# A change to a kernel

A Trainium2 kernel in Tile for eight cores. Each change is traced through the code before it is run; then its result is given, and at the end why.

## The inputs

From the reference program:

~~~python
kernel_name = 'mk_cond_resid_d2_seqx_r4_3ade89'
~~~

The reference program's inputs, by name, type and shape, before any split over the cores:

~~~text
x: bfloat16 [128, 64, 1024]
cond_128: bfloat16 [128, 128]
fside_S_0: bfloat16 [64]
L0_cond_weight: bfloat16 [64, 16, 9]
L0_cond_c_weight: bfloat16 [64, 128]
L1_cond_W0: bfloat16 [128, 128]
L1_cond_b0: bfloat16 [128]
L1_cond_W1: bfloat16 [128, 128]
L1_cond_b1: bfloat16 [128]
L1_cond_W2: bfloat16 [128, 8]
L1_cond_b2: bfloat16 [8]
L1_cond_weight: bfloat16 [8, 64, 64, 1]
L1_cond_bias_k: bfloat16 [8, 64]
~~~

## The kernel

This version passes the check below.

~~~python
import numpy as np
from concourse import mybir, bass
from concourse.libnrt import PhysicalAddress, get_dma_mask_from_physical, logical_to_physical_core_id
BF = mybir.dt.bfloat16
F32 = mybir.dt.float32
ALU = mybir.AluOpType
ACTF = mybir.ActivationFunctionType
NP = 8
GROUPS = [(0, 1), (1, 2), (2, 4), (4, 8)]
def input_shard_spec():
    m = ("core_a", "core_b", "hbm")
    return {"x": (m, None, None), "cond_128": (m, None)}
def _phys(lg, arm):
    return logical_to_physical_core_id(lg, arm.node_id_4, trn_type="TRN2")
def _nbits(m):
    return bin(m).count("1")
def _store_order():
    items = []
    for i in range(NP):
        t = 8.0 + 2.9 * i
        items.append((t, 0, i))
        for r in range(1, 4):
            items.append((t + 2.5, r, i))
        for r in range(4, 8):
            items.append((max(t + 3.0, 8.0 + 2.0 + 5.0 * (i + 1)), r, i))
    return [(r, i) for _, r, i in sorted(items)]
def kernel(tc, ins, outs):
    nc = tc.nc
    out = outs[0]
    x = ins["x"]
    with (
        tc.sbuf_pool(name="const", bufs=1) as cp,
        tc.sbuf_pool(name="work", bufs=3) as wp,
        tc.psum_pool(name="pprep", bufs=2) as pprep,
        tc.psum_pool(name="pconv", bufs=4) as pconv,
        tc.psum_pool(name="pout", bufs=2) as pout,
    ):
        recv = [cp.tile([128, 7, 1024], BF, name=f"recv{i}") for i in range(NP)]
        res = [cp.tile([128, 1024], BF, name=f"res{i}") for i in range(NP)]
        xg = [cp.tile([128, 2 * (b - a), 1032], BF, name=f"xg{a}") for a, b in GROUPS]
        xt = [xg[g][:, 2 * (i - a) : 2 * (i - a) + 2] for i in range(NP) for g, (a, b) in enumerate(GROUPS) if a <= i < b]
        with tc.manual_schedule():
            _compute(tc, nc, ins, x, cp, wp, pprep, pconv, pout, res, xg, xt)
        pid = nc.sync.partition_id()
        with tc.collective(replica_groups=[list(range(8))], shared_outs=[r[:] for r in recv], sems=2 * NP) as cc:
            for arm in tc.SwitchCoreId([mybir.EngineType.Pool]):
                lgc = arm.logical
                r = lgc % 8
                dst = _phys(lgc - r, arm)
                pa = PhysicalAddress.from_phys(dst)
                if r != 0:
                    mask = get_dma_mask_from_physical(arm.pa.phys, dst)
                    for i in range(NP):
                        cc.remote_dma(
                            recv[i][:, r - 1], res[i][:], remote_sem=cc.sems[2 * i + (r >= 4)], pid=pa.pnc,
                            routing_id=pa.rid, dma_engine_mask=mask,
                        )
                else:
                    cc.wait_entry_barrier(synchronizes=[q[:] for q in recv])
                    for i in range(NP):
                        for cls, rr in ((0, range(1, 4)), (1, range(4, 8))):
                            n = sum(_nbits(get_dma_mask_from_physical(_phys(lgc + q, arm), arm.pa.phys)) for q in rr)
                            cc.wait_inc(cc.sems[2 * i + cls], n, acquire=[recv[i][:, rr[0] - 1 : rr[-1]]])
        with tc.If(pid == 0):
            for r, i in _store_order():
                b = (r * NP + i) * 2
                src = res[i][:] if r == 0 else recv[i][:, r - 1]
                dst = out[b : b + 2].rearrange("b c l -> (b c) l")
                cuts = (0, 512, 1024) if r == 0 and i == 0 else (0, 1024)
                for u, v in zip(cuts, cuts[1:]):
                    nc.sync.dma_start(out=dst[:, u:v], in_=src[:, u:v])
def _compute(tc, nc, ins, x, cp, wp, pprep, pconv, pout, res, xg, xt):
    c_sb = cp.tile([16, 128], BF, name="c_sb")
    nc.sync.dma_start(out=c_sb[:], in_=ins["cond_128"][:, :])
    w0 = cp.tile([128, 128], BF, name="w0")
    nc.sync.dma_start(out=w0[:], in_=ins["L1_cond_W0"][:, :])
    rows = cp.tile([1, 392], BF, name="rows")
    b0r, b1r, b2r, fsr = rows[:, 0:128], rows[:, 128:256], rows[:, 256:264], rows[:, 264:328]
    nc.sync.dma_start(out=b0r, in_=ins["L1_cond_b0"][:].unsqueeze(0))
    w1 = cp.tile([128, 128], BF, name="w1")
    nc.sync.dma_start(out=w1[:], in_=ins["L1_cond_W1"][:, :])
    nc.sync.dma_start(out=b1r, in_=ins["L1_cond_b1"][:].unsqueeze(0))
    w2 = cp.tile([128, 8], BF, name="w2")
    nc.sync.dma_start(out=w2[:], in_=ins["L1_cond_W2"][:, :])
    nc.sync.dma_start(out=b2r, in_=ins["L1_cond_b2"][:].unsqueeze(0))
    def load_x(g):
        a, b = GROUPS[g]
        nc.sync.dma_start(out=xg[g][0:64, :, 4:1028], in_=x[2 * a : 2 * b].rearrange("b c l -> c b l"))
    load_x(0)
    warm = cp.tile([128, 128], BF, name="warm")
    nc.vector.memset(warm[:], 0.0)
    dmy = cp.tile([1, 8], F32, name="dmy")
    nc.vector.memset(dmy[:], 0.0)
    dmy2 = cp.tile([1, 8], F32, name="dmy2")
    nc.scalar.activation(dmy2[:], dmy[:], ACTF.Gelu)
    ones = cp.tile([1, 16], BF, name="ones")
    nc.vector.memset(ones[:], 1.0)
    ident = cp.tile([128, 128], BF, name="ident")
    nc.gpsimd.memset(ident[:], 0.0)
    nc.gpsimd.affine_select(
        out=ident[:], in_=ident[:], pattern=[[-1, 128]], compare_op=ALU.not_equal, fill=1.0, base=0, channel_multiplier=1
    )
    wc = cp.tile([64, 144], BF, name="wc")
    nc.gpsimd.dma_start(out=wc[:], in_=ins["L0_cond_weight"][:, :, :].rearrange("o c k -> o (c k)"))
    cw = cp.tile([64, 128], BF, name="cw")
    nc.sync.dma_start(out=cw[:], in_=ins["L0_cond_c_weight"][:, :])
    wk = cp.tile([128, 4, 64], BF, name="wk")
    nc.sync.dma_start(
        out=wk[:].rearrange("p a i -> p (a i)"),
        in_=ins["L1_cond_weight"][:, :, :, :].rearrange("k (oh ol) i u -> (k oh) (ol i u)", ol=4),
    )
    load_x(1)
    bkl = cp.tile([128, 4], BF, name="bkl")
    nc.gpsimd.dma_start(out=fsr, in_=ins["fside_S_0"][:].unsqueeze(0))
    nc.gpsimd.dma_start(out=bkl[:], in_=ins["L1_cond_bias_k"][:, :].rearrange("k (oh ol) -> (k oh) ol", ol=4))
    for g in range(2, len(GROUPS)):
        load_x(g)
    for g in range(len(GROUPS)):
        nc.vector.memset(xg[g][:, :, 0:4], 0.0)
        nc.vector.memset(xg[g][:, :, 1028:1032], 0.0)
    at = cp.tile([128, NP, 128], BF, name="at")
    nc.vector.memset(at[:], 0.0)
    gm = cp.tile([64, 4], BF, name="gm")
    m16 = cp.tile([128, 16], BF, name="m16")
    idh = cp.tile([128, 64], F32, name="idh")
    with nc.allow_low_precision("sums of zeros and a single one"):
        nc.vector.tensor_reduce(
            gm[:], ident[0:64, 0:64].rearrange("p (r c) -> p r c", r=4), axis=mybir.AxisListType.X, op=ALU.add
        )
        nc.vector.tensor_reduce(m16[:], ident[:].rearrange("p (k o) -> p o k", o=16), axis=mybir.AxisListType.X, op=ALU.add)
    nc.vector.tensor_tensor(idh[:], ident[:, 0:64], ident[:, 64:128], op=ALU.add)
    wcm = cp.tile([64, 4, 144], BF, name="wcm")
    wcv = wcm[:].rearrange("p r (c k) -> p k (r c)", k=9)
    def shift(i, eng, u=0, v=1031, ss=slice(0, 2)):
        eng.tensor_copy(xt[i][64:128, ss, u:v], xt[i][0:64, ss, u + 1 : v + 1])
    def ps(shape):
        return pprep.tile(shape, F32, tag="prep", name="prep")
    mm = nc.tensor.matmul
    wps = ps([128, 128])
    def warmup(n):
        for _ in range(n):
            mm(wps[:], lhsT=warm[:], rhs=warm[:], start=True, stop=True)
    cT_p = ps([128, 16])
    cT = cp.tile([128, 16], BF, name="cT")
    h_p = ps([128, 16])
    h1 = cp.tile([128, 16], BF, name="h1")
    h2_p = ps([128, 16])
    h2 = cp.tile([128, 16], BF, name="h2")
    lg = ps([16, 8])
    warmup(15)
    mm(cT_p[:], lhsT=c_sb[:], rhs=ident[0:16, 0:16], start=True, stop=True)
    nc.vector.tensor_copy(cT[:], cT_p[:])
    nc.vector.tensor_tensor(
        wcm[:], wc[:].unsqueeze(1).to_broadcast([64, 4, 144]), gm[:].unsqueeze(2).to_broadcast([64, 4, 144]), op=ALU.mult
    )
    warmup(3)
    mm(h_p[:], lhsT=w0[:], rhs=cT[:], start=True, stop=False)
    warmup(1)
    mm(h_p[:], lhsT=b0r, rhs=ones[:], start=False, stop=True)
    nc.scalar.activation(h1[:], h_p[:], ACTF.Gelu)
    warmup(4)
    mm(h2_p[:], lhsT=w1[:], rhs=h1[:], start=True, stop=False)
    warmup(1)
    mm(h2_p[:], lhsT=b1r, rhs=ones[:], start=False, stop=True)
    nc.scalar.activation(h2[:], h2_p[:], ACTF.Gelu)
    warmup(4)
    mm(lg[:], lhsT=h2[:], rhs=w2[:], start=True, stop=False)
    warmup(2)
    mm(lg[:], lhsT=ones[:], rhs=b2r, start=False, stop=True)
    warmup(5)
    lw_p = ps([128, 5, 64])
    for k in range(9):
        a, j = divmod(k, 2)
        o = lw_p[64 * j : 64 * j + 64, a]
        mm(o, lhsT=wcv[:, k], rhs=ident[0:64, 0:64], start=True, stop=(k != 4))
        if k == 4:
            mm(o, lhsT=ident[0:64, 0:64], rhs=ident[0:64, 0:64], start=False, stop=True)
    nm = cp.tile([16, 1], F32, name="nm")
    nc.vector.tensor_reduce(nm[:], lg[:], axis=mybir.AxisListType.X, op=ALU.max)
    d = cp.tile([16, 8], F32, name="d")
    nc.vector.tensor_scalar(d[:], lg[:], nm[:], None, op0=ALU.subtract)
    t = cp.tile([16, 8], F32, name="t")
    nc.scalar.activation(t[:], d[:], ACTF.Tanh, scale=0.5)
    lw = cp.tile([128, 5, 64], BF, name="lw")
    nc.scalar.copy(lw[:, 0:4], lw_p[:, 0:4])
    nc.scalar.copy(lw[0:64, 4], lw_p[0:64, 4])
    den = cp.tile([16, 8], F32, name="den")
    nc.vector.tensor_scalar(den[:], t[:], -1.0, 1.0, op0=ALU.mult, op1=ALU.add)
    rden = cp.tile([16, 8], F32, name="rden")
    nc.vector.reciprocal(rden[:], den[:])
    shift(0, nc.gpsimd, 0, 520, slice(1, 2))
    shift(0, nc.vector, 0, 520, slice(0, 1))
    e = cp.tile([16, 8], F32, name="e")
    se = cp.tile([16, 1], F32, name="se")
    nc.vector.scalar_tensor_tensor(e[:], t[:], 1.0, rden[:], op0=ALU.add, op1=ALU.mult, accum_out=se[:])
    rse = cp.tile([16, 1], F32, name="rse")
    nc.vector.reciprocal(rse[:], se[:])
    attr = cp.tile([16, 8, 16], BF, name="attr")
    nc.vector.tensor_scalar(attr[:], e[:].unsqueeze(2).to_broadcast([16, 8, 16]), rse[:], None, op0=ALU.mult)
    shift(0, nc.vector, 520, 1031)
    bkx = cp.tile([128, 16, 4], BF, name="bkx")
    nc.gpsimd.tensor_tensor(
        bkx[:], m16[:].unsqueeze(2).to_broadcast([128, 16, 4]), bkl[:].unsqueeze(1).to_broadcast([128, 16, 4]), op=ALU.mult
    )
    shift(1, nc.gpsimd)
    ys = [None] * NP
    def evac(eng, o, p, b):
        if eng == "a":
            nc.scalar.activation(o, p, ACTF.Identity, bias=b)
        else:
            nc.vector.tensor_scalar(o, p, b, None, op0=ALU.add)
    cpss = {}
    def conv_mm(i, u, v, taps=range(5)):
        if (i, u) not in cpss:
            cpss[i, u] = pconv.tile([128, 512], F32, name="cps")
        cps = cpss[i, u]
        for a in taps:
            kk = 128 if a < 4 else 64
            for s in range(2):
                mm(
                    cps[64 * s : 64 * s + 64, 0 : v - u], lhsT=lw[0:kk, a], rhs=xt[i][0:kk, s, u + 2 * a : v + 2 * a],
                    start=(a == 0), stop=(a == 4),
                )
    def conv_out(i, u, v, eng):
        if ys[i] is None:
            ys[i] = wp.tile([128, 1024], BF, name="y")
        evac(eng, ys[i][:, u:v], cpss[i, u][:, 0 : v - u], bias[:, i : i + 1])
    def stage2(i, u, v, eng):
        ops_ = pout.tile([128, 512], F32, name="ops")
        mm(ops_[:, 0 : v - u], lhsT=at[:, i], rhs=ys[i][:, u:v], start=True, stop=True)
        evac(eng, res[i][:, u:v], ops_[:, 0 : v - u], aggb[:, i : i + 1])
    conv_mm(0, 0, 256)
    cw_p = ps([128, 64])
    mm(cw_p[:], lhsT=cw[:], rhs=ident[0:64, 0:64], start=True, stop=True)
    cwT = cp.tile([128, 64], BF, name="cwT")
    nc.scalar.copy(cwT[:], cw_p[:])
    aT_p = ps([128, 16])
    mm(aT_p[:], lhsT=attr[:].rearrange("p k o -> p (k o)"), rhs=ident[0:16, 0:16], start=True, stop=True)
    R = cp.tile([128, 16, 16], BF, name="R")
    nc.vector.tensor_tensor(
        R[:], aT_p[:].unsqueeze(1).to_broadcast([128, 16, 16]), m16[:].unsqueeze(2).to_broadcast([128, 16, 16]), op=ALU.mult
    )
    attT = cp.tile([128, 16], BF, name="attT")
    nc.scalar.copy(attT[:], aT_p[:])
    conv_mm(0, 256, 512, (0, 1, 2))
    bi_p = ps([128, 8])
    cTs = cT[:].rearrange("p (a s) -> p s a", s=2)
    for s in range(2):
        o = bi_p[64 * s : 64 * s + 64]
        mm(o, lhsT=cwT[:], rhs=cTs[:, s], start=True, stop=False)
        mm(o, lhsT=fsr, rhs=ones[:, 0:8], start=False, stop=True)
    bias = cp.tile([128, 8], F32, name="bias")
    nc.scalar.copy(bias[:], bi_p[:])
    conv_out(0, 0, 256, "a")
    conv_mm(0, 256, 512, (3, 4))
    Rs = R[:].rearrange("p o (a s) -> p s o a", s=2)
    ag_p = ps([128, 4, 16, 8])
    for ol in range(4):
        for s in range(2):
            mm(ag_p[64 * s : 64 * s + 64, ol], lhsT=wk[:, ol], rhs=Rs[:, s], start=True, stop=True)
    ab_p = ps([128, 8])
    aTs = attT[:].rearrange("p (a s) -> p s a", s=2)
    for s in range(2):
        mm(ab_p[64 * s : 64 * s + 64], lhsT=bkx[:].rearrange("p a b -> p (a b)"), rhs=aTs[:, s], start=True, stop=True)
    aggb = cp.tile([128, 8], F32, name="aggb")
    def make_at(i):
        for s in range(2):
            q = slice(64 * s, 64 * s + 64)
            nc.vector.tensor_tensor(
                at[q, i, q].rearrange("p (h l) -> p l h", l=4), ag_p[q, :, :, i], idh[q].rearrange("p (h l) -> p l h", l=4), op=ALU.add
            )
    make_at(0)
    nc.scalar.copy(aggb[:], ab_p[:])
    conv_out(0, 256, 512, "v")
    conv_mm(0, 512, 768, (0, 1))
    stage2(0, 0, 256, "a")
    conv_mm(0, 512, 768, (2, 3, 4))
    stage2(0, 256, 512, "v")
    conv_mm(0, 768, 1024)
    conv_out(0, 512, 768, "a")
    conv_out(0, 768, 1024, "v")
    conv_mm(1, 0, 512)
    make_at(1)
    stage2(0, 512, 768, "a")
    stage2(0, 768, 1024, "v")
    conv_out(1, 0, 512, "a")
    for i in range(1, NP):
        if i + 1 < NP:
            shift(i + 1, nc.vector)
            make_at(i + 1)
        conv_mm(i, 512, 1024)
        conv_out(i, 512, 1024, "v")
        stage2(i, 0, 512, "a")
        if i + 1 < NP:
            conv_mm(i + 1, 0, 512)
            conv_out(i + 1, 0, 512, "a")
        stage2(i, 512, 1024, "v")
~~~

## The check

Each version is built for the chip and then run in the instruction-level simulator with its race detector on. The run must end, and the outputs must be finite and agree with the reference within bounds. A version can fail by a data race, a semaphore race, a deadlock, NaN or inf, wrong values, a read of memory that it has not written, or a refusal by the build. The simulator fills memory that was never written with NaN and refuses most reads of bytes that still belong to an earlier tile. Tile gives a tile its slot at its first write; tiles of one tag take their slots in the order in which the code first writes them, while other ready work may be reordered; a deadlock over slots is found when the kernel is built.

## Change 1, to the kernel above

~~~diff
--- before.py
+++ after.py
@@ -74,15 +74,15 @@
     nc.sync.dma_start(out=c_sb[:], in_=ins["cond_128"][:, :])
     w0 = cp.tile([128, 128], BF, name="w0")
     nc.sync.dma_start(out=w0[:], in_=ins["L1_cond_W0"][:, :])
-    rows = cp.tile([1, 392], BF, name="rows")
-    b0r, b1r, b2r, fsr = rows[:, 0:128], rows[:, 128:256], rows[:, 256:264], rows[:, 264:328]
-    nc.sync.dma_start(out=b0r, in_=ins["L1_cond_b0"][:].unsqueeze(0))
+    bc = cp.tile([128, 2], BF, name="bc")
+    rows = cp.tile([1, 72], BF, name="rows")
+    b2r, fsr = rows[:, 0:8], rows[:, 8:72]
+    nc.sync.dma_start(out=bc[:, 0:1], in_=ins["L1_cond_b0"][:].unsqueeze(1))
     w1 = cp.tile([128, 128], BF, name="w1")
     nc.sync.dma_start(out=w1[:], in_=ins["L1_cond_W1"][:, :])
-    nc.sync.dma_start(out=b1r, in_=ins["L1_cond_b1"][:].unsqueeze(0))
+    nc.sync.dma_start(out=bc[:, 1:2], in_=ins["L1_cond_b1"][:].unsqueeze(1))
     w2 = cp.tile([128, 8], BF, name="w2")
     nc.sync.dma_start(out=w2[:], in_=ins["L1_cond_W2"][:, :])
-    nc.sync.dma_start(out=b2r, in_=ins["L1_cond_b2"][:].unsqueeze(0))
     def load_x(g):
         a, b = GROUPS[g]
         nc.sync.dma_start(out=xg[g][0:64, :, 4:1028], in_=x[2 * a : 2 * b].rearrange("b c l -> c b l"))
@@ -95,11 +95,14 @@
     nc.scalar.activation(dmy2[:], dmy[:], ACTF.Gelu)
     ones = cp.tile([1, 16], BF, name="ones")
     nc.vector.memset(ones[:], 1.0)
+    half = cp.tile([16, 8], F32, name="half")
+    nc.vector.memset(half[:], 0.5)
     ident = cp.tile([128, 128], BF, name="ident")
     nc.gpsimd.memset(ident[:], 0.0)
     nc.gpsimd.affine_select(
         out=ident[:], in_=ident[:], pattern=[[-1, 128]], compare_op=ALU.not_equal, fill=1.0, base=0, channel_multiplier=1
     )
+    nc.gpsimd.dma_start(out=b2r, in_=ins["L1_cond_b2"][:].unsqueeze(0))
     wc = cp.tile([64, 144], BF, name="wc")
     nc.gpsimd.dma_start(out=wc[:], in_=ins["L0_cond_weight"][:, :, :].rearrange("o c k -> o (c k)"))
     cw = cp.tile([64, 128], BF, name="cw")
@@ -147,27 +150,31 @@
     h2_p = ps([128, 16])
     h2 = cp.tile([128, 16], BF, name="h2")
     lg = ps([16, 8])
+    def make_wcm(eng, r):
+        n = r.stop - r.start
+        eng.tensor_tensor(
+            wcm[:, r], wc[:].unsqueeze(1).to_broadcast([64, n, 144]), gm[:, r].unsqueeze(2).to_broadcast([64, n, 144]), op=ALU.mult
+        )
     warmup(15)
     mm(cT_p[:], lhsT=c_sb[:], rhs=ident[0:16, 0:16], start=True, stop=True)
     nc.vector.tensor_copy(cT[:], cT_p[:])
-    nc.vector.tensor_tensor(
-        wcm[:], wc[:].unsqueeze(1).to_broadcast([64, 4, 144]), gm[:].unsqueeze(2).to_broadcast([64, 4, 144]), op=ALU.mult
-    )
-    warmup(3)
-    mm(h_p[:], lhsT=w0[:], rhs=cT[:], start=True, stop=False)
-    warmup(1)
-    mm(h_p[:], lhsT=b0r, rhs=ones[:], start=False, stop=True)
-    nc.scalar.activation(h1[:], h_p[:], ACTF.Gelu)
     warmup(4)
-    mm(h2_p[:], lhsT=w1[:], rhs=h1[:], start=True, stop=False)
-    warmup(1)
-    mm(h2_p[:], lhsT=b1r, rhs=ones[:], start=False, stop=True)
-    nc.scalar.activation(h2[:], h2_p[:], ACTF.Gelu)
-    warmup(4)
+    mm(h_p[:], lhsT=w0[:], rhs=cT[:], start=True, stop=True)
+    nc.scalar.activation(h1[:], h_p[:], ACTF.Gelu, bias=bc[:, 0:1])
+    warmup(6)
+    mm(h2_p[:], lhsT=w1[:], rhs=h1[:], start=True, stop=True)
+    nc.scalar.activation(h2[:], h2_p[:], ACTF.Gelu, bias=bc[:, 1:2])
+    warmup(5)
     mm(lg[:], lhsT=h2[:], rhs=w2[:], start=True, stop=False)
-    warmup(2)
     mm(lg[:], lhsT=ones[:], rhs=b2r, start=False, stop=True)
-    warmup(5)
+    warmup(9)
+    nm = cp.tile([16, 1], F32, name="nm")
+    d = cp.tile([16, 8], F32, name="d")
+    nc.vector.tensor_tensor_reduce(d[:], lg[:], half[:], 1.0, -3.0e38, op0=ALU.mult, op1=ALU.max, accum_out=nm[:])
+    t = cp.tile([16, 8], F32, name="t")
+    nc.scalar.activation(t[:], lg[:], ACTF.Tanh, bias=nm[:], scale=-0.5)
+    make_wcm(nc.gpsimd, slice(2, 4))
+    make_wcm(nc.vector, slice(0, 2))
     lw_p = ps([128, 5, 64])
     for k in range(9):
         a, j = divmod(k, 2)
@@ -175,28 +182,22 @@
         mm(o, lhsT=wcv[:, k], rhs=ident[0:64, 0:64], start=True, stop=(k != 4))
         if k == 4:
             mm(o, lhsT=ident[0:64, 0:64], rhs=ident[0:64, 0:64], start=False, stop=True)
-    nm = cp.tile([16, 1], F32, name="nm")
-    nc.vector.tensor_reduce(nm[:], lg[:], axis=mybir.AxisListType.X, op=ALU.max)
-    d = cp.tile([16, 8], F32, name="d")
-    nc.vector.tensor_scalar(d[:], lg[:], nm[:], None, op0=ALU.subtract)
-    t = cp.tile([16, 8], F32, name="t")
-    nc.scalar.activation(t[:], d[:], ACTF.Tanh, scale=0.5)
     lw = cp.tile([128, 5, 64], BF, name="lw")
     nc.scalar.copy(lw[:, 0:4], lw_p[:, 0:4])
     nc.scalar.copy(lw[0:64, 4], lw_p[0:64, 4])
     den = cp.tile([16, 8], F32, name="den")
-    nc.vector.tensor_scalar(den[:], t[:], -1.0, 1.0, op0=ALU.mult, op1=ALU.add)
+    nc.vector.tensor_scalar(den[:], t[:], 1.0, None, op0=ALU.add)
     rden = cp.tile([16, 8], F32, name="rden")
     nc.vector.reciprocal(rden[:], den[:])
     shift(0, nc.gpsimd, 0, 520, slice(1, 2))
     shift(0, nc.vector, 0, 520, slice(0, 1))
-    e = cp.tile([16, 8], F32, name="e")
+    num = cp.tile([16, 8], F32, name="num")
     se = cp.tile([16, 1], F32, name="se")
-    nc.vector.scalar_tensor_tensor(e[:], t[:], 1.0, rden[:], op0=ALU.add, op1=ALU.mult, accum_out=se[:])
+    nc.vector.scalar_tensor_tensor(num[:], t[:], 1.0, rden[:], op0=ALU.subtract, op1=ALU.mult, accum_out=se[:])
     rse = cp.tile([16, 1], F32, name="rse")
     nc.vector.reciprocal(rse[:], se[:])
     attr = cp.tile([16, 8, 16], BF, name="attr")
-    nc.vector.tensor_scalar(attr[:], e[:].unsqueeze(2).to_broadcast([16, 8, 16]), rse[:], None, op0=ALU.mult)
+    nc.vector.tensor_scalar(attr[:], num[:].unsqueeze(2).to_broadcast([16, 8, 16]), rse[:], None, op0=ALU.mult)
     shift(0, nc.vector, 520, 1031)
     bkx = cp.tile([128, 16, 4], BF, name="bkx")
     nc.gpsimd.tensor_tensor(
@@ -229,20 +230,18 @@
         ops_ = pout.tile([128, 512], F32, name="ops")
         mm(ops_[:, 0 : v - u], lhsT=at[:, i], rhs=ys[i][:, u:v], start=True, stop=True)
         evac(eng, res[i][:, u:v], ops_[:, 0 : v - u], aggb[:, i : i + 1])
-    conv_mm(0, 0, 256)
     cw_p = ps([128, 64])
     mm(cw_p[:], lhsT=cw[:], rhs=ident[0:64, 0:64], start=True, stop=True)
     cwT = cp.tile([128, 64], BF, name="cwT")
     nc.scalar.copy(cwT[:], cw_p[:])
+    warmup(8)
+    conv_mm(0, 0, 256, (0, 1, 2))
     aT_p = ps([128, 16])
     mm(aT_p[:], lhsT=attr[:].rearrange("p k o -> p (k o)"), rhs=ident[0:16, 0:16], start=True, stop=True)
     R = cp.tile([128, 16, 16], BF, name="R")
     nc.vector.tensor_tensor(
         R[:], aT_p[:].unsqueeze(1).to_broadcast([128, 16, 16]), m16[:].unsqueeze(2).to_broadcast([128, 16, 16]), op=ALU.mult
     )
-    attT = cp.tile([128, 16], BF, name="attT")
-    nc.scalar.copy(attT[:], aT_p[:])
-    conv_mm(0, 256, 512, (0, 1, 2))
     bi_p = ps([128, 8])
     cTs = cT[:].rearrange("p (a s) -> p s a", s=2)
     for s in range(2):
@@ -251,8 +250,11 @@
         mm(o, lhsT=fsr, rhs=ones[:, 0:8], start=False, stop=True)
     bias = cp.tile([128, 8], F32, name="bias")
     nc.scalar.copy(bias[:], bi_p[:])
+    conv_mm(0, 0, 256, (3, 4))
+    attT = cp.tile([128, 16], BF, name="attT")
+    nc.scalar.copy(attT[:], aT_p[:])
+    conv_mm(0, 256, 512)
     conv_out(0, 0, 256, "a")
-    conv_mm(0, 256, 512, (3, 4))
     Rs = R[:].rearrange("p o (a s) -> p s o a", s=2)
     ag_p = ps([128, 4, 16, 8])
     for ol in range(4):
@@ -271,7 +273,7 @@
             )
     make_at(0)
     nc.scalar.copy(aggb[:], ab_p[:])
-    conv_out(0, 256, 512, "v")
+    conv_out(0, 256, 512, "a")
     conv_mm(0, 512, 768, (0, 1))
     stage2(0, 0, 256, "a")
     conv_mm(0, 512, 768, (2, 3, 4))
~~~

### Trace

1. The diff, hunk by hunk.
- Loads: `rows` shrinks from 392 to 72 columns. b0 and b1 become columns of a new `bc` [128, 2] BF.
- `half` [16, 8] F32 is added, and the b2 load moves to the gpsimd queue.
- MLP: the two K=1 bias matmuls go, and Gelu takes `bias=bc[...]`. Warmup counts change.
- Softmax: `tensor_tensor_reduce`, then Tanh reading `lg` with bias `nm` and scale -0.5. `wcm` is built in two halves by two engines.
- `den`, `num` and `attr` get new signs.
- `warmup(8)` is placed after `cwT`, so `wps` (tag "prep", 2 bufs) lives longer. The conv(0) pieces and the `attT` copy move.
- `conv_out(0, 256, 512)` goes from "v" to "a".

2. New load shapes. `ins["L1_cond_b0"][:].unsqueeze(1)` is [128, 1] and the target `bc[:, 0:1]` is [128, 1]; b1 goes to `bc[:, 1:2]`. Both columns are written before any Gelu reads them, under that name. `b2r` is columns 0:8 and `fsr` is 8:72, which is 64 wide, as `lhsT=fsr` needs for a 64-partition output. Does any reader still use `b0r` or `b1r`? Both matmuls naming them are deleted. `b2r` is written by the gpsimd DMA ahead of its matmul, and `fsr` keeps its own DMA. No unwritten byte is read. The two-byte runs are slow, but element-aligned.

3. Is a BF bias legal on ScalarE? The Trainium skill's page on activation tables says bias and scale work as per-partition SBUF pointers with bf16 or fp32 operands. It gives no explicit dtype rule for the pointer by itself, so a small builder risk remains. In value, Gelu(W.T c + b) is unchanged: the old bias matmul placed b0 on output partition m, and `bc` places b0[m] on partition m.

4. MLP accumulation. `h_p` and `h2_p` are now single matmuls with `start=True, stop=True`. `lg` keeps two matmuls, start then stop, with no other group in its bank. The warmups write `wps`, a separate tile and bank.

5. Softmax algebra. `nm` = max over 8 of lg*0.5*1.0, starting from -3.0e38, which is finite in fp32. Then t = tanh(-0.5*lg + nm) = tanh((max - lg)/2), in [0, 1]. `den` = t + 1, in [1, 2]. `num` = (t - 1)/(t + 1) = -exp(lg - max), since (1 - tanh(z))/(1 + tanh(z)) = exp(-2z). `se` sums `num`, giving minus the softmax denominator. At the maximum logit t = 0 and num = -1, so `se` is at most -1 and its reciprocal is finite. `attr` = num*rse, a negative times a negative, the right positive weight. The suspected sign fault closes at `op0=ALU.subtract` together with `rse[:]`.

6. Operands of the reduce: `lg` is PSUM, `half` SBUF, `d` and `nm` SBUF F32. The Trainium skill's PSUM page allows at most one PSUM tensor input for VectorE, and only `lg` is one. `d` is written and never read, which is harmless. `half` is memset earlier on the vector engine. Two engines read `lg`, but Tanh needs `nm`, so it follows the reduce and the bank reads cannot overlap.

7. `wcm` halves. With slice(2, 4), n = 2: `wcm[:, r]` is [64, 2, 144], `wc` broadcasts to [64, 2, 144], and `gm[:, r]` goes from [64, 2] to [64, 2, 144]. slice(0, 2) has the same shapes, and together they cover r = 0..3. GpSimd touches only SBUF. `gm` comes from the vector reduction, a tracked dependency. `wcv[:, k]` spans both halves, so the lw matmuls depend on both writers. No unordered access appears.

8. Prep slots, the main suspicion: does holding `wps` through `warmup(8)` close a cycle? First writes run wps, cT_p, h_p, h2_p, lg, lw_p, cw_p, aT_p, bi_p, ag_p, ab_p.
- wps takes slot 0. cT_p takes slot 1 and frees it at the `cT` copy. h_p, h2_p and lg follow in slot 1, each freed by its reader.
- lw_p needs lg released by the reduce and by Tanh. Neither depends on a lw matmul.
- cw_p is new to this squeeze: slot 0 is still wps, so it waits for the two `lw` copies on ScalarE. They depend only on lw matmuls already ahead on TensorE, and stand before the `cwT` copy on ScalarE.
- `warmup(8)` then writes wps, still live, and wps ends.
- aT_p and bi_p take the two slots, freed by the `cwT` copy and the last warmup, both earlier.

9. The later tiles. bi_p is released by the `bias` copy, and aT_p by `R` (vector) and `attT` (scalar). On ScalarE the order is cwT, bias, attT, conv_out(0,0,256). attT needs only the aT_p matmul, which precedes bi_p on TensorE. ag_p takes bi_p's slot or aT_p's, and ab_p the other; both releases depend only on earlier matmuls. ab_p needs `attT` anyway. ag_p is 4*16*8*4 = 2048 bytes, one bank. ag_p then holds its slot until make_at(7), and no further prep tile is wanted. No cycle.

10. Conv split. `conv_mm(0, 0, 256, (0, 1, 2))` gives start at a = 0, and `(3, 4)` gives stop at a = 4. All five taps run once on the same `cpss[0, 0]`. Between them only prep banks are written, so no other `start` clears its bits. s = 0 and s = 1 lie on separate quadrants. The piece 256..512 runs all taps in one call. `conv_out(0, 0, 256)` comes after tap 4 and after `bias`. pconv first-write order stays (0,0), (0,256), (0,512), (0,768), (1,0).

11. `conv_out(0, 256, 512, "a")` follows the `aggb` copy on ScalarE and precedes stage2(0, 0, 256, "a"). It needs `cpss[0, 256]`, finished earlier, and `bias`. stage2(0, 256, 512) reads `ys[0][:, 256:512]` afterwards. The aggb copy waits on ab_p matmuls already issued. A middle trip of the final loop (i = 3) and the last (i = 7) are untouched by the diff.

12. The collective section, semaphores and stores do not change, and `res` is still written in full: for i = 0 by four 256-wide pieces.

13. Weighing: no race, cycle or unwritten read was found, and the algebra returns the same weights. The riskiest access is cw_p's slot under the longer-lived `wps`, closed by `nc.scalar.copy(lw[0:64, 4], lw_p[0:64, 4])`, which waits on nothing later. What remains is builder acceptance of the bf16 bias and of the reduce form. The forecast is a pass.

Verdict before the run: it passes the check (chance of passing: 82 in 100).

### Result

The version passed the check.

## Why change 1 passed

A near version read memory that it had not written, or went out of bounds:

~~~text
concourse.bass_interp.WorkerFailure: Worker process crashed during simulation: 1 (exit code 1), 2 (exit code 1), 3 (exit code 1), 5 (exit code 1), 6 (exit code 1), 7 (exit code 1), 8 (exit code 1)
Worker 1 raised RuntimeError: Attempt to read data for sbuf tensor wcm_188 (id: 46) accessed memory that's uninitialized
(The other workers' errors are in this exception's `raised`, and on stderr.)
~~~

From that version to this one:

~~~diff
--- before.py
+++ after.py
@@ -169,4 +169,11 @@
     mm(lg[:], lhsT=ones[:], rhs=b2r, start=False, stop=True)
     warmup(9)
+    nm = cp.tile([16, 1], F32, name="nm")
+    d = cp.tile([16, 8], F32, name="d")
+    nc.vector.tensor_tensor_reduce(d[:], lg[:], half[:], 1.0, -3.0e38, op0=ALU.mult, op1=ALU.max, accum_out=nm[:])
+    t = cp.tile([16, 8], F32, name="t")
+    nc.scalar.activation(t[:], lg[:], ACTF.Tanh, bias=nm[:], scale=-0.5)
+    make_wcm(nc.gpsimd, slice(2, 4))
+    make_wcm(nc.vector, slice(0, 2))
     lw_p = ps([128, 5, 64])
     for k in range(9):
@@ -176,11 +183,4 @@
         if k == 4:
             mm(o, lhsT=ident[0:64, 0:64], rhs=ident[0:64, 0:64], start=False, stop=True)
-    nm = cp.tile([16, 1], F32, name="nm")
-    d = cp.tile([16, 8], F32, name="d")
-    nc.vector.tensor_tensor_reduce(d[:], lg[:], half[:], 1.0, -3.0e38, op0=ALU.mult, op1=ALU.max, accum_out=nm[:])
-    t = cp.tile([16, 8], F32, name="t")
-    nc.scalar.activation(t[:], lg[:], ACTF.Tanh, bias=nm[:], scale=-0.5)
-    make_wcm(nc.gpsimd, slice(2, 4))
-    make_wcm(nc.vector, slice(0, 2))
     lw = cp.tile([128, 5, 64], BF, name="lw")
     nc.scalar.copy(lw[:, 0:4], lw_p[:, 0:4])
~~~

Change 1 builds `wcm` in two pieces, on two engines, at a new point, which makes its place in the code the easiest thing to break. Its only readers are the nine matmuls with `lhsT=wcv[:, k]`, where `wcv` is a view of all four `r` slices.

In this version `make_wcm(nc.gpsimd, slice(2, 4))` and `make_wcm(nc.vector, slice(0, 2))` stand before the `for k in range(9)` loop. Together they cover r = 0 to 3, so each matmul follows both writers.

The near version has the same two calls after the loop. Its run stops with "sbuf tensor wcm_188 ... accessed memory that's uninitialized". The message names the tensor, not the instruction; the reader is likely the k = 0 matmul. The deciding rule comes from the message and the check's statement: reading unwritten memory, as a matmul does here through `lhsT=wcv[:, k]`, is refused. Dependencies are taken from accesses in the order the code makes them, so a write placed later is held behind the read and cannot feed it.

The moved block also carries the reduce and Tanh. They still follow the last `lg` matmul and release its `prep` slot for `lw_p`. What the near version would compute on a chip was not run.

The trace in hindsight. The forecast was right. Step 7 decided it: the slices cover r = 0..3 and the matmuls depend on both writers. It does not state that both `make_wcm` calls precede the `k` loop, which is what makes that dependency exist. Step 13 ranked the `cw_p` slot as riskiest and did not name `wcm`; the near version shows that `wcm` was the live danger. The slot sequence in step 8 recounts correctly.

The pass settles the doubts of steps 3 and 13 for this check: the bf16 Gelu bias and the `tensor_tensor_reduce` form were accepted. One item of step 1 is wrong, without effect on the forecast: `attr` gets no new sign, since its line only swaps `e[:]` for `num[:]` and its value stays positive, as step 5 finds.

To carry over. When a producer is split and moved, as `wcm` is here, check that every piece is written in the code before the first read, and that the pieces together cover the slices the reading view spans.
